# A change to a kernel

A Trainium2 kernel in raw Bass. Each change is traced through the code before it is run; then its result is given, and at the end why.

## The inputs

The reference program's inputs, by name, type and shape:

~~~text
L0_attn_x: float32 [4, 1024, 256]
L0_attn_Wq_down: float32 [256, 1024]
L0_attn_Wk_down: float32 [256, 1024]
L0_attn_Wv_down: float32 [256, 1024]
L0_attn_Wq_up_c: float32 [64, 8]
L0_attn_Wq_up_e: float32 [64, 8]
L0_attn_Wk_up_c: float32 [64, 8]
L0_attn_Wk_up_e: float32 [64, 8]
L0_attn_Wv_up: float32 [64, 16]
L0_attn_Wc: float32 [256, 256]
L0_ffn_gate_weight: float32 [8, 256]
L0_ffn_gate_up_proj: float32 [8, 512, 256]
L0_ffn_down_proj: float32 [8, 256, 256]
L0_ffn_similarity_matrix: float32 [8, 8]
~~~

## The kernel

This version passes the check below. Parts that the changes do not touch are left out, as marked.

~~~python
from contextlib import ExitStack
import numpy as np
import concourse.bass as bass
import concourse.mybir as mybir
F32 = mybir.dt.float32
F32R = mybir.dt.float32r
BF16 = mybir.dt.bfloat16
I32 = mybir.dt.int32
U32 = mybir.dt.uint32
ALU = mybir.AluOpType
ACT = mybir.ActivationFunctionType
AX = mybir.AxisListType
P = 128
EPS = 1e-5
THRESHOLD = 0.7
BIG = 1e30
class Shapes:
    def __init__(self, x, gate_up, H=16):
        self.B, self.T, self.C = x.shape
        self.N = self.B * self.T
        self.NT = self.N // P
        self.E, f2, _ = gate_up.shape
# ... lines 23 to 25 left out
        self.CC = self.C // P
# ... lines 27 to 30 left out
class Seq:
    def __init__(self, engine, sem):
        self.engine, self.sem, self.n = engine, sem, 0
    def then(self, instruction):
# ... lines 35 to 44 stand in the diff
        ps = lambda n, s: ctx.enter_context(nc.psum_tensor(f"{name}_{n}", s, F32))
        room = [0]
# ... lines 47 to 55 stand in the diff
        sim = sb("sim", [P, E, E])
        stats, mv = sb("stats", [P, NT, 6]), sb("mv", [P, NT, 2])
        std, rstd, shift = (sb(n, [P, NT]) for n in ("std", "rstd", "shift"))
        middle = sb("middle", [P, CC, E])
        oh = sb("oh", [P, NT, 2, E], BF16)
        count, carry = sb("count", [P, NT, E], BF16), sb("carry", [P, NQ + 1, G, E], BF16)
        eq, cand, rest = (sb(n, [P, G, E]) for n in ("eq", "cand", "rest"))
        least, top = sb("least", [P, G]), [sb(f"top{k}", [P, NT]) for k in range(2)]
        some, firsts = sb("some", [P, E]), sb("firsts", [P, E])
        mine = sb("mine", [P, G, 2, E])
        rank = sb("rank", [P, NT, 2])
        rank_i, lo_i, hi_i = (sb(n, [P, NT, 2], I32) for n in ("rank_i", "lo_i", "hi_i"))
        lo, hi = sb("lo", [P, NT, 2]), sb("hi", [P, NT, 2])
        begin, begun = xT[0][:, 0, :].rearrange("p (t k e) -> p t k e", k=2, e=E), sb("begun", [P, NT, 2])
        oh_lo = sb("oh_lo", [P, 2 * NT, P], BF16)
# ... lines 71 to 77 stand in the diff
            sb(n, [P, E]) for n in ("primary", "lack", "best", "best_j", "use", "goal", "step"))
# ... lines 79 to 106 stand in the diff
            half = ng // 2
            for i in range(2):
                at = slice(i * half, (i + 1) * half)
                yield stage[e % 2][:, at], [w[:, e * ng + i * half:e * ng + (i + 1) * half] for w in wgu]
# ... lines 111 to 116 stand in the diff
                def weights(e):
                    if e >= 2:
                        sp.wait_ge(wlo_done, 3 * (e - 1))
                    for part, src in ((slice(0, ng), gu_d), (slice(ng, None), dn_d)):
# ... lines 121 to 207 stand in the diff
                                      start=i == 0 and a == 0, stop=i == CH - 1 and a == 7)
# ... lines 209 to 262 stand in the diff
                T = seq.then
                def measure(h):
                    if x_d is not None:
                        dve.wait_ge(x_in[piece(h)], 16)
                    for t in range(W * h, W * h + W):
                        dve.bn_stats(stats[:, t, :], X[:, t, :]).then_inc(stat_done, 1)
# ... lines 269 to 316 stand in the diff
                    m.then_inc(lo_made, 1)
                def block_places(i):
                    if i >= 3:
                        dve.wait_ge(used, i - 2)
                    dve.tensor_tensor(oh_tp[i % 3][:, :, 0, :], iota_b[:, :].unsqueeze(1).to_broadcast([P, 8, NB]),
                                      cols(hi[:, :, :])[:, 8 * i:8 * i + 8].unsqueeze(2).to_broadcast([P, 8, NB]),
                                      ALU.is_equal).then_inc(hi_made, 1)
                by_j = lambda a: a.unsqueeze(1).to_broadcast([P, E, E])
                by_e = lambda a: a.unsqueeze(2).to_broadcast([P, E, E])
                T(dve.memset(carry[:, 0, :, :], 0.0))
# ... lines 327 to 374 stand in the diff
                T(dve.tensor_tensor(simm[:, :, :], simm[:, :, :], by_j(lack[:, :]), ALU.add))
# ... lines 376 to 382 stand in the diff
                T(dve.tensor_tensor(slot_p[:, :], slots_ps[:, 1, :], slot_p[:, :], ALU.mult))
                T(dve.scalar_tensor_tensor(slot_e[:, :], slots_ps[:, 0, :], 0.0, consts["slot_id"][:, :],
                                           ALU.is_equal, ALU.mult))
# ... lines 386 to 394 stand in the diff
                T(dve.tensor_tensor(goal[:, :], best_j[:, :], iota_e[:, :], ALU.subtract))
                T(dve.tensor_tensor(goal[:, :], goal[:, :], use[:, :], ALU.mult))
# ... lines 397 to 405 left out
                dve.wait_ge(odds_done, 1)
# ... lines 407 to 410 left out
def moe(nc, sh, name, X, weight, x_d, out_d, gate_d, sim_d, gu_d, dn_d, xn_d, ys_d, wgu, wdn, consts, out_done, spare, early):
    NT, E, C, F, CC, NB = sh.NT, sh.E, sh.C, sh.F, sh.CC, sh.NB
    ctx = ExitStack()
    with ctx:
        sb = lambda n, s, d=F32: ctx.enter_context(nc.sbuf_tensor(f"{name}_{n}", s, d))
        held = []
        def sem(n):
            held.append(nc.alloc_semaphore(f"{name}_{n}"))
            return held[-1]
# ... lines 420 to 435 stand in the diff
            act_g, h = ([sb1(f"{n}{j}", [P, F]) for j in range(2)] for n in ("act_g", "h"))
            psX, psH = ([ps1(f"{n}{j}", [P, 4, P])[:, 0:CC, :] for j in range(2)] for n in ("psX", "psH"))
            psG, psY = ([ps1(f"{n}{j}", [P, 512]) for j in range(2)] for n in ("psG", "psY"))
            flat = lambda t: t[:, :, :].rearrange("p c n -> p (c n)")
            assert NB % R == 0
            with nc.Block(f"{name}_experts") as block:
# ... lines 442 to 453 stand in the diff
                    def scatter(b):
# ... lines 455 to 462 stand in the diff
                        if b >= 2:
                            scatter(b - 2)
                    for j in range(R):
                        pool.wait_ge(stored[j], 16 * (NB // R))
                @block.tensor
                def _(pe):
# ... lines 469 to 477 left out
                    def turn_x(b):
                        pe.wait_ge(gathered[b % R], 16 * (b // R + 1))
                        for c in range(CC):
                            m = pe.transpose(psX[b % 2][:, c, :], xg[b % R][:, c * P:(c + 1) * P], consts["ident"][:, :])
                        m.then_inc(x_turned, 1)
                    def gate_and_up(b):
# ... lines 484 to 486 left out
                        if b >= 2:
                            pe.wait_ge(h_done, b - 1)
                        three(psG[b % 2][:, :], x_hi[b % 2], x_lo[b % 2], wgu, expert[b] * (CC * 2 * F), 2 * F
                              ).then_inc(gu_done, 1)
                    def turn_h(b):
                        pe.wait_ge(h_done, b + 1)
# ... lines 493 to 558 left out
        with ExitStack() as c1:
# ... lines 560 to 583 left out
            def _(sp):
# ... lines 585 to 591 left out
                for g in range(NG):
                    sp.wait_ge(o_done, W * g + W)
                    sp.dma_start(out_t[:, W * g:W * g + W, :], X[:, W * g:W * g + W, :]).then_inc(out_done, 16)
# ... lines 595 to 597 left out
HALF = 512
SPARE = 9 * 1024
PACKS = ("ke", "ks", "kc", "qe", "qs", "qc")
BASE = {"kc": 0, "ke": 1, "qc": 2, "qe": 3, "ks": 6, "qs": 7}
class AttentionWeights:
    def __init__(self, nc, sh, ctx):
        sb = lambda n, s, d=F32: ctx.enter_context(nc.sbuf_tensor(f"a_{n}", s, d))
        self.scale = float(sh.DH) ** -0.5
# ... lines 606 to 608 left out
        self.high = sb("mask_high", [P, 2, P // 2], BF16)
# ... lines 610 to 617 left out
class Early:
    def __init__(self, nc, sh, ctx, spare, w_d, up_d, wc_d, rope_d):
        self.sh, self.w_d, self.up_d, self.wc_d, self.rope_d = sh, w_d, up_d, wc_d, rope_d
        size = sh.H // 2 * sh.C
        self.down = [spare[:, w * size:(w + 1) * size].rearrange("p (r c) -> p r c", c=sh.C) for w in range(3)]
        at = 3 * size
# ... lines 624 to 628 left out
        sem = lambda n: ctx.enter_context(nc.semaphore(f"early_{n}"))
        self.up_clear, self.up_in, self.wc_in, self.rope_in = (sem(n) for n in ("up_clear", "up_in", "wc_in", "rope_in"))
# ... lines 631 to 640 stand in the diff
        for w in (1, 0, 2):
            for h in range(2):
                at = h * DH
                for piece in self.up_d[w]:
                    width = piece.shape[1]
                    sp.dma_start(self.up[64 * h:64 * h + 64, w, at:at + width], piece).then_inc(self.up_in, 16)
                    at += width
def attention(nc, sh, X, weight, ys_d, early, spare, consts, held):
    with ExitStack() as ctx:
        made = AttentionWeights(nc, sh, ctx)
# ... lines 651 to 659 left out
def project(nc, sh, X, weight, ys_d, VP, QD, KD, made, early, spare, consts, held):
    C, CC, H, DH, T, PR = sh.C, sh.CC, sh.H, sh.DH, sh.T, sh.H // 2
    NG, PER, NP, NF = sh.N // HALF, HALF // P, len(PACKS), 3
    ident, w_eff, w_c = consts["ident"], made.w_eff, made.w_c
    assert PER == 4 and CC == 2
    with ExitStack() as ctx:
        sb = lambda n, s, d=F32: ctx.enter_context(nc.sbuf_tensor(f"p_{n}", s, d))
        sem = lambda n: ctx.enter_context(nc.semaphore(f"p_{n}"))
# ... lines 668 to 670 left out
        stats, mv = two("stats", [P, PER, 6]), two("mv", [P, PER, 2])
        std, rstd, shift = two("std", [P, PER]), two("rstd", [P, PER]), two("shift", [P, PER])
# ... lines 673 to 677 left out
        XN = two("XN", [P, PER, C])
        part0 = two("part0", [P, PER, C])
        yg = [[sb(f"yg{k}{j}", [P, PER, C]) for j in range(NF)] for k in range(2)]
        psT = [ctx.enter_context(nc.psum_tensor(f"p_psT{c}", [P, HALF], F32)) for c in range(CC)]
# ... lines 682 to 685 left out
        ones, mask_made = sem("ones"), sem("mask_made")
        folded, fhi_done, flo_done, w_ready = (sem(n) for n in ("folded", "fhi_done", "flo_done", "w_ready"))
        y_in = [sem(f"y_in{j}") for j in range(NF)]
        part_done, xs_done, x_done, counted, var_done, std_done, rs_done, xn_done, turned, xhi_done, xlo_done = (
            sem(n) for n in ("part_done", "xs_done", "x_done", "counted", "var_done", "std_done", "rs_done", "xn_done",
                             "turned", "xhi_done", "xlo_done"))
        packed, p_read, chi_done, summed, ehi_done, elo_done, v_made, v_out = (
            sem(n) for n in ("packed", "p_read", "chi_done", "summed", "ehi_done", "elo_done", "v_made", "v_out"))
# ... lines 694 to 705 left out
        with nc.Block("project") as block:
# ... lines 707 to 713 left out
                def store(k, g):
                    j, b, at = g % 2, g // 2, (g % 2) * HALF
                    D = KD if k[0] == "k" else QD
                    for part, tile in enumerate((hi, lo)):
                        row = part * DH + (DH // 2 if k[1] == "e" else 0)
                        sp.dma_start(D[b * H:(b + 1) * H, row:row + DH // 2, at:at + HALF],
                                     tile[k][j].bitcast(F32)).then_inc(stored[k][j], 16)
# ... lines 721 to 741 left out
                def turn(g):
                    pe.wait_ge(xn_done, PER * (g + 1))
                    for c in range(CC):
                        if g >= 1:
                            pe.wait_ge(xlo_done, 2 * (g - 1) + c + 1)
                        for t in range(PER):
                            m = pe.transpose(psT[c][:, t * P:(t + 1) * P], XN[g % 2][:, t, c * P:(c + 1) * P], ident[:, :])
                        m.then_inc(turned, 1)
# ... lines 750 to 797 left out
                def deviate(g):
                    act.wait_ge(var_done, PER * (g + 1))
                    if g >= 2:
                        act.wait_ge(rs_done, 2 * (g - 1))
                    act.activation(std[g % 2][:, :], mv[g % 2][:, :, 1], ACT.Sqrt, bias=consts["eps"][:, 0:1]
                                   ).then_inc(std_done, 1)
                def normal(g):
                    act.wait_ge(rs_done, 2 * (g + 1))
                    if g >= 2:
                        act.wait_ge(turned, 2 * (g - 1))
                    for a in range(PER):
                        act.activation(XN[g % 2][:, a, :], X[:, PER * g + a, :], ACT.Identity, bias=shift[g % 2][:, a:a + 1],
                                       scale=rstd[g % 2][:, a:a + 1]).then_inc(xn_done, 1)
                def high(g):
                    for c in range(CC):
                        act.wait_ge(turned, 2 * g + c + 1)
                        if g >= 2:
                            act.wait_ge(v_made, 2 * (g - 1))
                        act.activation(x_hi[g % 2][:, c, :], psT[c][:, :], ACT.Copy).then_inc(xhi_done, 1)
# ... lines 817 to 883 left out
                def invert(g):
                    j = g % 2
                    dve.wait_ge(std_done, g + 1)
                    if g >= 2:
                        dve.wait_ge(xn_done, PER * (g - 1))
                    dve.reciprocal(rstd[j][:, :], std[j][:, :]).then_inc(rs_done, 1)
                    dve.wait_ge(rs_done, 2 * g + 1)
                    dve.scalar_tensor_tensor(shift[j][:, :], mv[j][:, :, 0], -1.0, rstd[j][:, :], ALU.mult, ALU.mult
                                             ).then_inc(rs_done, 1)
# ... lines 893 to 944 left out
            def _(pool):
# ... lines 946 to 966 left out
                Q = P // 2
# ... lines 968 to 997 left out
class Order:
    LEAD = 14
# ... lines 1000 to 1008 left out
        self.G = sh.B * sh.H // 2
        self.n = self.PER * self.G
        assert sh.T == 2 * HALF and HALF == 4 * P
        assert sum(n for f in self.FILLS for _, _, n in f) == self.PER * HALF
# ... lines 1013 to 1023 left out
    def place(self, i, part):
        return sum(self.span(*q)[1] for q in self.STEPS[i][:part])
# ... lines 1026 to 1028 left out
    B, T, CC, H, DH = sh.B, sh.T, sh.CC, sh.H, sh.DH
    PR = H // 2
    order = Order(sh)
    G, L, PER, at_s, at_row = order.G, order.LEAD, order.PER, order.at_s, order.at_row
    Q, K3, NM, NS, NP, NK, LAG = P // 2, 3 * DH, 2, 3, 5, 4, 3
    ident, mask_low, mask_high = consts["ident"], made.low, made.high
    with ExitStack() as ctx:
        sb = lambda n, s, d=F32: ctx.enter_context(nc.sbuf_tensor(f"h_{n}", s, d))
        sem = lambda n: ctx.enter_context(nc.semaphore(f"h_{n}"))
# ... lines 1038 to 1040 left out
        part = [sb(f"part{r}", [P, 2, 2, 4]) for r in range(2)]
        least = [sb(f"least{r}", [P, 2, 8]) for r in range(2)]
        row = [sb(f"row{r}", [16, P], F32R) for r in range(2)]
# ... lines 1044 to 1053 left out
        loaded, ones = ([sem(f"{n}{r}") for r in range(NK)] for n in ("loaded", "ones"))
        moved = [sem(f"moved{r}") for r in range(2)]
# ... lines 1056 to 1064 left out
                def load(p):
                    r = p % NK
                    if p >= NK:
                        sp.wait_ge(s_filled, at_s[PER * (p - NK) + PER - 1] + 2)
                    for h in range(2):
                        k, q = (tile[r][64 * h:64 * h + K3, :].bitcast(F32) for tile in (KT, QT))
                        sp.dma_start(k[0:DH, :], KD[2 * p + h, 0:DH, :]).then_inc(loaded[r], 16)
                        sp.dma_start(k[DH:K3, :], KD[2 * p + h, :, :]).then_inc(loaded[r], 16)
                        sp.dma_start(q[0:2 * DH, :], QD[2 * p + h, :, :]).then_inc(loaded[r], 16)
                        sp.dma_start(q[2 * DH:K3, :], QD[2 * p + h, 0:DH, :]).then_inc(loaded[r], 16)
# ... lines 1075 to 1082 left out
                def store(p):
                    sp.wait_ge(o_read, p + 1)
                    for h in range(2):
                        for z in range(2):
                            j = 2 * h + z
                            sp.dma_start(OD[2 * p + h, :, :].rearrange("d (q z c) -> d q z c", q=2, z=2)[:, :, z, :],
                                         OT[p % 2][32 * j:32 * j + 32, :, :]).then_inc(o_out[p % 2], 16)
# ... lines 1090 to 1179 left out
                def across(p, out):
                    pe.wait_ge(least_done, p + 1)
                    return pe.matmul(out[0:16, 0:P], least[p % 2][:, :, :].rearrange("p h t -> p (h t)"), ident[:, :],
                                     start=True, stop=True)
# ... lines 1184 to 1308 left out
    B, C, CC, T = sh.B, sh.C, sh.CC, sh.T
# ... lines 1310 to 1312 left out
        sb = lambda n, s, d=F32: ctx.enter_context(nc.sbuf_tensor(f"o_{n}", s, d))
        sem = lambda n: ctx.enter_context(nc.semaphore(f"o_{n}"))
        y_hi, y_lo = ([sb(f"{n}{j}", [P, CC, HALF], F32R) for j in range(2)] for n in ("y_hi", "y_lo"))
        psW = [ctx.enter_context(nc.psum_tensor(f"o_psW{j}", [P, 2, C], F32)) for j in range(4)]
        yhi_done, ylo_done, summed, x_done = (sem(n) for n in ("yhi_done", "ylo_done", "summed", "x_done"))
# ... lines 1318 to 1355 left out
    NT, E, NB = sh.NT, sh.E, sh.NB
    sb = lambda n, s, d=F32: ctx.enter_context(nc.sbuf_tensor(n, s, d))
    c = {
        "ident": sb("ident", [P, P]), "ones": sb("ones", [P, P]),
        "iota_e": sb("iota_e", [P, E]), "iota_e8": sb("iota_e8", [P, E]),
        "iota_b": sb("iota_b", [P, NB]), "slot_id": sb("slot_id", [P, NB]),
        "p_idx": sb("p_idx", [P, 1]), "eps": sb("eps", [P, 1]),
        "ones_b": sb("ones_b", [P, P], BF16), "upper_b": sb("upper_b", [P, P], BF16), "iota_fb": sb("iota_fb", [P, P], BF16),
    }
    with nc.semaphore("made") as made, nc.Block("constants") as block:
# ... lines 1366 to 1387 left out
        consts = make_constants(nc, sh, ctx)
        out_done = ctx.enter_context(nc.semaphore("out_done"))
        spare = ctx.enter_context(nc.sbuf_tensor("spare", [P, SPARE], F32))
        early = Early(nc, sh, ctx, spare, (wq_down, wk_down, wv_down), ups, wc, rope)
        X = ctx.enter_context(nc.sbuf_tensor("X", [P, sh.NT, sh.C], F32))
        weight = ctx.enter_context(nc.sbuf_tensor("weight", [P, 2, sh.NT], F32))
# ... lines 1394 to 1414 left out
    sh = Shapes(x, a["ffn_gate_up_proj"])
# ... lines 1416 to 1433 left out
~~~

## The check

Each version is built for the chip and then run in the instruction-level simulator with its race detector on. The run must end, and the outputs must be finite and agree with the reference within bounds. A version can fail by a data race, a semaphore race, a deadlock, NaN or inf, wrong values, a read of memory that it has not written, or a refusal by the build. The simulator fills memory that was never written with NaN and refuses most reads of bytes that still belong to an earlier tile.

## Change 1, to the kernel above

~~~diff
--- before.py
+++ after.py
@@ -35,10 +35,18 @@
         self.n += 1
         instruction.then_inc(self.sem, 1)
         self.engine.wait_ge(self.sem, self.n)
-def gate(nc, sh, name, sem, X, weight, x_d, gate_d, sim_d, gu_d, dn_d, xn_d, wgu, wdn, slot_u, block_expert, spare, consts):
+def gate(nc, sh, name, sem, X, weight, x_d, gate_d, sim_d, gu_d, dn_d, xn_d, wgu, wdn, slot_u, block_expert, spare, consts,
+         xg, gathered):
     NT, E, C, F, CC, NB = sh.NT, sh.E, sh.C, sh.F, sh.CC, sh.NB
-    W, G, RX = 4, 8, 3
-    NH, NQ, CH = NT // W, NT // G, 2 * NT // 8
+    W, RA, RB = 4, 2, 2
+    NH, CH = NT // W, 2 * NT // 8
+    FROM = (0, NT // 2, NT)
+    NQ, G = len(FROM) - 1, NT // 2
+    size = lambda q: FROM[q + 1] - FROM[q]
+    tiles = lambda q: slice(FROM[q], FROM[q + 1])
+    batch_of = lambda t: sum(1 for f in FROM[1:-1] if t >= f)
+    BY_DVE = (NH - 3, NH - 2, NH - 1)
+    BY_ACT = tuple(range(NH - 3))
     ng, nd = CC * 2 * F, CC * C
     with ExitStack() as ctx:
         sb = lambda n, s, d=F32: ctx.enter_context(nc.sbuf_tensor(f"{name}_{n}", s, d))
@@ -47,9 +55,8 @@
         def part(width):
             room[0] += width
             return spare[:, room[0] - width:room[0]]
-        XN = [part(W * C).rearrange("p (t c) -> p t c", c=C) for j in range(RX)]
+        XA, XB = ([part(W * C).rearrange("p (t c) -> p t c", c=C) for j in range(n)] for n in (RA, RB))
         xT = [part(CC * W * P).rearrange("p (c n) -> p c n", c=CC) for j in range(2)]
-        lgT = [part(W * P)[0:E, :] for j in range(2)]
         stage = [part(ng + nd) for j in range(2)]
         assert room[0] <= SPARE
         gate_w = sb("gate", [P, CC, E])
@@ -71,7 +78,7 @@
         oh_tp = [sb(f"oh_tp{j}", [P, 8, 2, NB], BF16) for j in range(3)]
         gap, odds, weigh = sb("gap", [P, NT]), sb("odds", [P, NT]), sb("weigh", [P, NT])
         nblk_i, nblk_j = sb("nblk_i", [P, E], I32), sb("nblk_j", [P, E], I32)
-        blocks, starts, starts_p = (sb(n, [P, E]) for n in ("blocks", "starts", "starts_p"))
+        blocks, starts = (sb(n, [P, E]) for n in ("blocks", "starts"))
         below = sb("below", [P, E, E])
         simm, eqs, moved = (sb(n, [P, E, E]) for n in ("simm", "eqs", "moved"))
         primary, lack, best, best_j, use, goal, step = (
@@ -79,28 +86,27 @@
         started = xT[1][:, :, :].rearrange("p c n -> p (c n)")[:, 0:NB * E].rearrange("p (b e) -> p b e", e=E)
         be_f = sb("be_f", [P, NB])
         slot_p, slot_e, slot_i = sb("slot_p", [P, NB]), sb("slot_e", [P, NB]), sb("slot_i", [P, NB], I32)
-        psT = [ps(f"psT{c}", [P, 512]) for c in range(CC)]
-        psL = ps("psL", [P, 512])
-        logits = [ps(f"logits{j}", [P, 512]) for j in range(2)]
-        psR = [ps(f"psR{j}", [P, 512]) for j in range(2)]
+        psT = [[ps(f"psT{j}{c}", [P, 512]) for c in range(CC)] for j in range(2)]
+        logits = [ps(f"logits{q}", [P, 512]) for q in range(NQ)]
+        psR = ps("psR", [P, 512])
         slots_ps = ps("slots_ps", [P, 2, NB])
+        TOT, ONE = NT * E, NT * E + 64
         gate_in, sim_in = sem("gate_in"), sem("sim_in")
         x_in = [sem(f"x_in{j}") for j in range(5)] if x_d is not None else None
-        xn_out = [sem(f"xn_out{j}") for j in range(RX)]
+        xa_out, xb_out = [sem(f"xa_out{j}") for j in range(RA)], [sem(f"xb_out{j}") for j in range(RB)]
         w_in = [sem(f"w_in{j}") for j in range(2)]
         whi_done, wlo_done = sem("whi_done"), sem("wlo_done")
-        stat_done, var_done, std_done, rs_done, xn_done = (
-            sem(n) for n in ("stat_done", "var_done", "std_done", "rs_done", "xn_done"))
-        turned, xt_done, scored, lgt_done, lg_done, lg_read = (
-            sem(n) for n in ("turned", "xt_done", "scored", "lgt_done", "lg_done", "lg_read"))
-        counted, ranked, placed, gap_done, odds_done, summed, centred = (
-            sem(n) for n in ("counted", "ranked", "placed", "gap_done", "odds_done", "summed", "centred"))
+        stat_done, var_done, std_done, rs_done, xa_done, xb_done = (
+            sem(n) for n in ("stat_done", "var_done", "std_done", "rs_done", "xa_done", "xb_done"))
+        turned, xt_done, scored, counted, ranked, gap_done, odds_done, summed, centred, slots_done = (
+            sem(n) for n in ("turned", "xt_done", "scored", "counted", "ranked", "gap_done", "odds_done", "summed", "centred",
+                             "slots_done"))
         lo_made, hi_made, p_made, used, dvs = (sem(n) for n in ("lo_made", "hi_made", "p_made", "used", "dvs"))
         x_t = x_d.rearrange("(t p) c -> p t c", p=P) if x_d is not None else None
         xn_t = xn_d.rearrange("(t p) c -> p t c", p=P)
         iota_e, iota_e8, iota_b, p_idx, ident = (consts[k] for k in ("iota_e", "iota_e8", "iota_b", "p_idx", "ident"))
-        over_e = lambda a: a.unsqueeze(2).to_broadcast([P, G, E])
-        over_t = lambda a: a.unsqueeze(1).to_broadcast([P, G, E])
+        over_e = lambda a, n: a.unsqueeze(2).to_broadcast([P, n, E])
+        over_t = lambda a, n: a.unsqueeze(1).to_broadcast([P, n, E])
         cols = lambda a: a.rearrange("p t k -> p (t k)")
         ones_b, upper_b, iota_fb = (consts[k] for k in ("ones_b", "upper_b", "iota_fb"))
         def parts(e):
@@ -111,6 +117,12 @@
             yield stage[e % 2][:, ng:], [w[:, e * nd:(e + 1) * nd] for w in wdn]
         def piece(h):
             return h if h < 2 else h // 2 + 1
+        def row(h):
+            if h in BY_ACT:
+                n = BY_ACT.index(h)
+                return XA[n % RA], xa_done, xa_out[n % RA], n // RA, W * (n + 1)
+            n = BY_DVE.index(h)
+            return XB[n % RB], xb_done, xb_out[n % RB], n // RB, W * (n + 1)
         with nc.Block(f"{name}_gate") as block:
             @block.sync
             def _(sp):
@@ -121,87 +133,92 @@
                         sp.dma_start(stage[e % 2][:, part].rearrange("p (c f) -> p c f", c=CC),
                                      src[e, :, :].rearrange("(c p) f -> p c f", p=P)).then_inc(w_in[e % 2], 16)
                 def load(j):
-                    at = slice(W * j, W * j + W) if j < 2 else slice(G * (j - 1), G * j)
-                    sp.dma_start(X[:, at, :], x_t[:, at, :]).then_inc(x_in[j], 16)
+                    at = slice(W * j, W * j + W) if j < 2 else slice(2 * W * (j - 1), 2 * W * j)
+                    if x_d is not None:
+                        sp.dma_start(X[:, at, :], x_t[:, at, :]).then_inc(x_in[j], 16)
                 def store(h):
-                    sp.wait_ge(xn_done, W * (h + 1))
-                    sp.dma_start(xn_t[:, W * h:W * h + W, :], XN[h % RX][:, :, :]).then_inc(xn_out[h % RX], 16)
+                    src, made, landed, _, n = row(h)
+                    sp.wait_ge(made, n)
+                    sp.dma_start(xn_t[:, W * h:W * h + W, :], src[:, :, :]).then_inc(landed, 16)
                 sp.dma_start(gate_w[:, :, :], gate_d.rearrange("(c p) e -> p c e", p=P)).then_inc(gate_in, 16)
-                if x_d is not None:
-                    for j in range(5):
-                        load(j)
+                load(0)
+                load(1)
+                load(2)
                 weights(0)
+                load(3)
+                load(4)
+                weights(1)
                 sp.dma_start(sim[:, :, :], sim_d.unsqueeze(0).to_broadcast([P, E, E])).then_inc(sim_in, 16)
-                weights(1)
-                for h in range(NH):
-                    store(h)
-                    if 1 <= h < E - 1:
-                        weights(h + 1)
-                for j in range(RX):
-                    sp.wait_ge(xn_out[j], 16 * len(range(j, NH, RX)))
+                weights(2)
+                store(BY_DVE[0])
+                store(BY_DVE[1])
+                store(0)
+                weights(3)
+                store(1)
+                weights(4)
+                store(2)
+                store(BY_DVE[2])
+                store(3)
+                weights(5)
+                store(4)
+                weights(6)
+                weights(7)
+                for j in range(RA):
+                    sp.wait_ge(xa_out[j], 16 * len(BY_ACT[j::RA]))
+                for j in range(RB):
+                    sp.wait_ge(xb_out[j], 16 * len(BY_DVE[j::RB]))
             @block.tensor
             def _(pe):
                 def turn(h):
                     if x_d is not None:
                         pe.wait_ge(x_in[piece(h)], 16)
                     for c in range(CC):
-                        if h >= 1:
-                            pe.wait_ge(xt_done, CC * (h - 1) + c + 1)
+                        if h >= 2:
+                            pe.wait_ge(xt_done, CC * (h - 2) + c + 1)
                         for t in range(W):
-                            m = pe.transpose(psT[c][:, t * P:(t + 1) * P], X[:, W * h + t, c * P:(c + 1) * P], ident[:, :])
+                            m = pe.transpose(psT[h % 2][c][:, t * P:(t + 1) * P], X[:, W * h + t, c * P:(c + 1) * P], ident[:, :])
                         m.then_inc(turned, 1)
                 def score(h):
                     pe.wait_ge(xt_done, CC * (h + 1))
-                    if h >= 1:
-                        pe.wait_ge(lgt_done, h)
-                    for c in range(CC):
-                        m = pe.matmul(psL[0:E, :], middle[:, c, :], xT[h % 2][:, c, :], start=c == 0, stop=c == CC - 1)
+                    q = batch_of(W * h)
+                    for t in range(W):
+                        at = (W * h + t - FROM[q]) * E
+                        for c in range(CC):
+                            m = pe.matmul(logits[q][:, at:at + E], xT[h % 2][:, c, t * P:(t + 1) * P], middle[:, c, :],
+                                          start=c == 0, stop=c == CC - 1)
                     m.then_inc(scored, 1)
-                def back(h):
-                    q = h // 2
-                    pe.wait_ge(lgt_done, h + 1)
-                    if q >= 2:
-                        pe.wait_ge(lg_read, q - 1)
-                    for t in range(W):
-                        at = ((h % 2) * W + t) * E
-                        m = pe.transpose(logits[q % 2][:, at:at + E], lgT[h % 2][:, t * P:(t + 1) * P], ident[0:E, 0:E])
-                    m.then_inc(lg_done, 1)
                 def ranks(q):
                     pe.wait_ge(counted, q + 1)
-                    if q >= 2:
-                        pe.wait_ge(placed, q - 1)
-                    out = psR[q % 2]
+                    out, n = psR[:, FROM[q] * E:FROM[q + 1] * E], size(q)
                     flat = lambda a: a.rearrange("p t e -> p (t e)")
-                    pe.matmul(out[:, 0:G * E], upper_b[:, :], flat(count[:, G * q:G * q + G, :]), start=True, stop=False)
-                    for j in range(1, G):
-                        pe.matmul(out[:, j * E:G * E], ones_b[:, :], flat(count[:, G * q:G * q + G - j, :]),
+                    pe.matmul(out, upper_b[:, :], flat(count[:, tiles(q), :]), start=True, stop=False)
+                    for j in range(1, n):
+                        pe.matmul(out[:, j * E:n * E], ones_b[:, :], flat(count[:, FROM[q]:FROM[q + 1] - j, :]),
                                   start=False, stop=False)
-                    m = pe.matmul(out[:, 0:G * E], ones_b[:, :], flat(carry[:, q, :, :]), start=False, stop=True)
+                    m = pe.matmul(out, ones_b[:, :], flat(carry[:, q, 0:n, :]), start=False, stop=True)
                     if q == NQ - 1:
-                        pe.matmul(out[:, G * E:2 * G * E], ones_b[:, :], flat(carry[:, NQ, :, :]), start=True, stop=True)
-                        for i in range(NQ):
-                            m = pe.matmul(out[:, 2 * G * E:3 * G * E], ones_b[:, :], oh[:, G * i:G * i + G, 0, :],
-                                          start=i == 0, stop=i == NQ - 1)
+                        pe.matmul(psR[:, TOT:TOT + E], ones_b[:, :], carry[:, NQ, 0, :], start=True, stop=True)
+                        for i in range(2):
+                            m = pe.matmul(psR[:, ONE:ONE + G * E], ones_b[:, :], oh[:, G * i:G * i + G, 0, :],
+                                          start=i == 0, stop=i == 1)
                     m.then_inc(ranked, 1)
                 pe.wait_ge(gate_in, 16)
                 for c in range(CC):
-                    m = pe.matmul(psR[0][:, 0:E], consts["ones"][:, :], gate_w[:, c, :], start=c == 0, stop=c == CC - 1)
+                    m = pe.matmul(psR[:, 0:E], consts["ones"][:, :], gate_w[:, c, :], start=c == 0, stop=c == CC - 1)
                 m.then_inc(summed, 1)
-                for h in range(NH + 2):
-                    if h < NH:
-                        turn(h)
-                    if h == 1:
-                        pe.wait_ge(centred, 1)
-                    if 1 <= h <= NH:
-                        score(h - 1)
-                    if h >= 2:
-                        back(h - 2)
-                    if h >= 5 and h % 2:
-                        ranks((h - 5) // 2)
-                ranks(NQ - 1)
+                turn(0)
+                turn(1)
+                pe.wait_ge(centred, 1)
+                for h in range(NH):
+                    score(h)
+                    if h + 2 < NH:
+                        turn(h + 2)
+                    if h == NH - 2:
+                        ranks(0)
+                ranks(1)
                 for i in range(CH):
                     pe.wait_ge(p_made, i + 1)
-                    pe.wait_ge(lo_made, (8 * i) // (2 * G) + 1)
+                    pe.wait_ge(lo_made, batch_of(4 * i) + 1)
                     for a in range(8):
                         m = pe.matmul(slots_ps[:, :, :].rearrange("p a b -> p (a b)"), oh_lo[:, 8 * i + a, :],
                                       oh_tp[i % 3][:, a, :, :].rearrange("p a b -> p (a b)"),
@@ -209,54 +226,65 @@
                     m.then_inc(used, 1)
             @block.scalar
             def _(act):
-                def deviate(h):
-                    act.wait_ge(var_done, W * (h + 1))
-                    at = slice(W * h, W * h + W)
-                    act.activation(std[:, at], mv[:, at, 1], ACT.Sqrt, bias=consts["eps"][:, 0:1]).then_inc(std_done, 1)
                 def normal(h):
-                    act.wait_ge(rs_done, 2 * (h + 1))
-                    if h >= RX:
-                        act.wait_ge(xn_out[h % RX], 16 * (h // RX))
+                    dst, made, landed, before, _ = row(h)
+                    if before:
+                        act.wait_ge(landed, 16 * before)
                     for a in range(W):
                         t = W * h + a
-                        act.activation(XN[h % RX][:, a, :], X[:, t, :], ACT.Identity, bias=shift[:, t:t + 1],
-                                       scale=rstd[:, t:t + 1]).then_inc(xn_done, 1)
+                        act.activation(dst[:, a, :], X[:, t, :], ACT.Identity, bias=shift[:, t:t + 1],
+                                       scale=rstd[:, t:t + 1]).then_inc(made, 1)
                 def evacuate(h):
                     for c in range(CC):
                         act.wait_ge(turned, CC * h + c + 1)
                         if h >= 2:
                             act.wait_ge(scored, h - 1)
-                        act.activation(xT[h % 2][:, c, :], psT[c][:, :], ACT.Copy).then_inc(xt_done, 1)
-                def across(h):
-                    act.wait_ge(scored, h + 1)
-                    if h >= 2:
-                        act.wait_ge(lg_done, h - 1)
-                    act.activation(lgT[h % 2][:, :], psL[0:E, :], ACT.Copy).then_inc(lgt_done, 1)
+                        act.activation(xT[h % 2][:, c, :], psT[h % 2][c][:, :], ACT.Copy).then_inc(xt_done, 1)
                 def high(e):
                     act.wait_ge(w_in[e % 2], 32 * (e // 2 + 1))
                     for src, (h, _) in parts(e):
                         act.activation(h, src, ACT.Copy).then_inc(whi_done, 1)
-                for h in range(NH + 2):
-                    if h < NH:
-                        evacuate(h)
-                        deviate(h)
-                    if 1 <= h <= NH:
-                        across(h - 1)
-                        normal(h - 1)
-                    if h >= 2:
-                        high(h - 2)
+                for h in range(NH):
+                    evacuate(h)
+                    if h == 5:
+                        high(0)
+                    if h == 6:
+                        high(1)
+                act.wait_ge(var_done, NT)
+                act.activation(std[:, :], mv[:, :, 1], ACT.Sqrt, bias=consts["eps"][:, 0:1]).then_inc(std_done, 1)
+                act.wait_ge(rs_done, 2)
+                normal(0)
+                high(2)
+                normal(1)
+                normal(2)
+                high(3)
+                normal(3)
+                high(4)
+                normal(4)
                 act.wait_ge(gap_done, 1)
                 act.activation(odds[:, :], gap[:, :], ACT.Exp).then_inc(odds_done, 1)
+                high(5)
                 for i in range(CH):
                     act.wait_ge(hi_made, i + 1)
                     act.activation(oh_tp[i % 3][:, :, 1, :], oh_tp[i % 3][:, :, 0, :], ACT.Copy, scale=p_idx[:, 0:1]
                                    ).then_inc(p_made, 1)
+                    if i == 3:
+                        high(6)
+                high(7)
             @block.gpsimd
             def _(pool):
                 for e in range(E):
                     for n, (src, (h, l)) in enumerate(parts(e)):
                         pool.wait_ge(whi_done, 3 * e + n + 1)
                         pool.tensor_tensor(l, src, h.bitcast(F32), ALU.subtract).then_inc(wlo_done, 1)
+                pool.wait_ge(slots_done, 1)
+                for j in range(RA):
+                    pool.wait_ge(xa_out[j], 16 * len(BY_ACT[j::RA]))
+                for j in range(RB):
+                    pool.wait_ge(xb_out[j], 16 * len(BY_DVE[j::RB]))
+                for b, rows in enumerate(xg):
+                    pool.indirect_dma_start(rows[:, :], None, xn_d[:, :],
+                                            bass.IndirectOffsetOnAxis(ap=slot_u[:, b, 0:1], axis=0)).then_inc(gathered[b], 16)
             @block.vector
             def _(dve):
                 seq = Seq(dve, dvs)
@@ -269,48 +297,53 @@
                     for t in range(W * h, W * h + W):
                         dve.wait_ge(stat_done, t + 1)
                         dve.bn_aggr(mv[:, t, :], stats[:, t, :]).then_inc(var_done, 1)
-                def invert(h):
-                    at = slice(W * h, W * h + W)
-                    dve.wait_ge(std_done, h + 1)
-                    dve.reciprocal(rstd[:, at], std[:, at]).then_inc(rs_done, 1)
-                    dve.wait_ge(rs_done, 2 * h + 1)
-                    dve.scalar_tensor_tensor(shift[:, at], mv[:, at, 0], -1.0, rstd[:, at], ALU.mult, ALU.mult
-                                             ).then_inc(rs_done, 1)
+                def invert():
+                    dve.wait_ge(std_done, 1)
+                    dve.reciprocal(rstd[:, :], std[:, :]).then_inc(rs_done, 1)
+                    dve.wait_ge(rs_done, 1)
+                    dve.scalar_tensor_tensor(shift[:, :], mv[:, :, 0], -1.0, rstd[:, :], ALU.mult, ALU.mult).then_inc(rs_done, 1)
+                    dve.wait_ge(rs_done, 2)
+                def normal(h):
+                    dst, made, landed, before, _ = row(h)
+                    if before:
+                        dve.wait_ge(landed, 16 * before)
+                    for a in range(W):
+                        t = W * h + a
+                        dve.tensor_scalar(dst[:, a, :], X[:, t, :], rstd[:, t:t + 1], shift[:, t:t + 1], ALU.mult, ALU.add
+                                          ).then_inc(made, 1)
                 def choose(q, k, source):
-                    at = slice(G * q, G * q + G)
+                    at, n = tiles(q), size(q)
                     T(dve.tensor_reduce(top[k][:, at], source, AX.X, ALU.max))
-                    T(dve.tensor_tensor(eq[:, :, :], source, over_e(top[k][:, at]), ALU.is_equal))
-                    T(dve.scalar_tensor_tensor(cand[:, :, :], eq[:, :, :], -float(E), over_t(iota_e8[:, :]),
+                    T(dve.tensor_tensor(eq[:, 0:n, :], source, over_e(top[k][:, at], n), ALU.is_equal))
+                    T(dve.scalar_tensor_tensor(cand[:, 0:n, :], eq[:, 0:n, :], -float(E), over_t(iota_e8[:, :], n),
                                                ALU.mult, ALU.add))
-                    T(dve.tensor_reduce(least[:, :], cand[:, :, :], AX.X, ALU.min))
-                    T(dve.tensor_tensor(oh[:, at, k, :], over_t(iota_e[:, :]), over_e(least[:, :]), ALU.is_equal))
+                    T(dve.tensor_reduce(least[:, 0:n], cand[:, 0:n, :], AX.X, ALU.min))
+                    T(dve.tensor_tensor(oh[:, at, k, :], over_t(iota_e[:, :], n), over_e(least[:, 0:n], n), ALU.is_equal))
                 def choices(q):
-                    at = slice(G * q, G * q + G)
-                    lg = logits[q % 2][:, 0:G * E].rearrange("p (t e) -> p t e", e=E)
-                    dve.wait_ge(lg_done, 2 * q + 2)
+                    at, n = tiles(q), size(q)
+                    lg = logits[q][:, 0:n * E].rearrange("p (t e) -> p t e", e=E)
+                    dve.wait_ge(scored, FROM[q + 1] // W)
                     choose(q, 0, lg)
-                    T(dve.scalar_tensor_tensor(rest[:, :, :], oh[:, at, 0, :], -BIG, lg, ALU.mult, ALU.add))
-                    dve.engine_nop().then_inc(lg_read, 1)
-                    choose(q, 1, rest[:, :, :])
+                    T(dve.scalar_tensor_tensor(rest[:, 0:n, :], oh[:, at, 0, :], -BIG, lg, ALU.mult, ALU.add))
+                    choose(q, 1, rest[:, 0:n, :])
                     c = count[:, at, :]
                     T(dve.tensor_tensor(c, oh[:, at, 0, :], oh[:, at, 1, :], ALU.add))
                     T(dve.tensor_reduce(some[:, :], c.rearrange("p t e -> p e t"), AX.X, ALU.add))
-                    T(dve.tensor_tensor(carry[:, q + 1, :, :], carry[:, q, :, :], over_t(some[:, :]), ALU.add))
+                    T(dve.tensor_tensor(carry[:, q + 1, :, :], carry[:, q, :, :], over_t(some[:, :], G), ALU.add))
                     dve.engine_nop().then_inc(counted, 1)
                 def place(q):
-                    at = slice(G * q, G * q + G)
-                    r = psR[q % 2][:, 0:G * E].rearrange("p (t e) -> p t e", e=E).unsqueeze(2).to_broadcast([P, G, 2, E])
+                    at, n = tiles(q), size(q)
+                    r = psR[:, FROM[q] * E:FROM[q + 1] * E].rearrange("p (t e) -> p t e", e=E)
                     dve.wait_ge(ranked, q + 1)
-                    T(dve.tensor_tensor(mine[:, :, :, :], oh[:, at, :, :], r, ALU.mult))
-                    dve.engine_nop().then_inc(placed, 1)
-                    T(dve.tensor_reduce(rank[:, at, :], mine[:, :, :, :], AX.X, ALU.add))
+                    T(dve.tensor_tensor(mine[:, 0:n, :, :], oh[:, at, :, :], r.unsqueeze(2).to_broadcast([P, n, 2, E]), ALU.mult))
+                    T(dve.tensor_reduce(rank[:, at, :], mine[:, 0:n, :, :], AX.X, ALU.add))
                     T(dve.tensor_copy(rank_i[:, at, :], rank[:, at, :]))
                     dve.tensor_single_scalar(hi_i[:, at, :], rank_i[:, at, :], 7, ALU.arith_shift_right)
                     T(dve.tensor_single_scalar(lo_i[:, at, :], rank_i[:, at, :], P - 1, ALU.bitwise_and))
                     dve.tensor_copy(hi[:, at, :], hi_i[:, at, :])
                     T(dve.tensor_copy(lo[:, at, :], lo_i[:, at, :]))
                 def low_places(q):
-                    for t in range(G * q, G * q + G):
+                    for t in range(FROM[q], FROM[q + 1]):
                         for k in range(2):
                             m = dve.tensor_scalar(oh_lo[:, 2 * t + k, :], iota_fb[:, :], lo[:, t, k:k + 1],
                                                   float(sh.Y0 // P + t + NT * k), ALU.is_equal, ALU.mult)
@@ -327,48 +360,41 @@
                 T(dve.tensor_tensor(below[:, :, :], by_e(iota_e[:, :]), by_j(iota_e[:, :]), ALU.is_gt))
                 dve.wait_ge(summed, 1)
                 dve.wait_ge(gate_in, 16)
-                dve.scalar_tensor_tensor(middle[:, :, :], psR[0][:, 0:E].unsqueeze(1).to_broadcast([P, CC, E]), -1.0 / C,
+                dve.scalar_tensor_tensor(middle[:, :, :], psR[:, 0:E].unsqueeze(1).to_broadcast([P, CC, E]), -1.0 / C,
                                          gate_w[:, :, :], ALU.mult, ALU.add).then_inc(centred, 1)
-                for h in range(NH + 1):
-                    if h < NH:
-                        measure(h)
-                    if h >= 1:
-                        invert(h - 1)
-                    if h == 4:
-                        choices(0)
+                for h in range(6):
+                    measure(h)
+                choices(0)
+                measure(6)
+                measure(7)
                 choices(1)
+                invert()
+                normal(BY_DVE[0])
+                normal(BY_DVE[1])
+                T(dve.tensor_tensor(gap[:, :], top[1][:, :], top[0][:, :], ALU.subtract))
+                dve.tensor_tensor(gap[:, :], gap[:, :], rstd[:, :], ALU.mult).then_inc(gap_done, 1)
                 place(0)
                 low_places(0)
-                choices(2)
-                place(1)
-                low_places(1)
-                choices(3)
-                T(dve.tensor_tensor(gap[:, :], top[1][:, :], top[0][:, :], ALU.subtract))
-                dve.tensor_tensor(gap[:, :], gap[:, :], rstd[:, :], ALU.mult).then_inc(gap_done, 1)
-                place(2)
-                low_places(2)
                 dve.wait_ge(ranked, NQ)
-                totals = psR[(NQ - 1) % 2][:, G * E:G * E + E]
-                T(dve.tensor_scalar(nblk_i[:, :], totals, float(P - 1), None, ALU.add))
+                T(dve.tensor_scalar(nblk_i[:, :], psR[:, TOT:TOT + E], float(P - 1), None, ALU.add))
                 T(dve.tensor_single_scalar(nblk_j[:, :], nblk_i[:, :], 7, ALU.arith_shift_right))
                 T(dve.tensor_copy(blocks[:, :], nblk_j[:, :]))
                 T(dve.tensor_tensor(eqs[:, :, :], below[:, :, :], by_j(blocks[:, :]), ALU.mult))
                 T(dve.tensor_reduce(starts[:, :], eqs[:, :, :], AX.X, ALU.add))
-                place(NQ - 1)
+                place(1)
                 T(dve.tensor_tensor(begin[:, :, :, :].rearrange("p t k e -> p (t k) e"),
                                     oh[:, :, :, :].rearrange("p t k e -> p (t k) e"),
                                     starts[:, :].unsqueeze(1).to_broadcast([P, 2 * NT, E]), ALU.mult))
                 T(dve.tensor_reduce(begun[:, :, :], begin[:, :, :, :], AX.X, ALU.add))
                 T(dve.tensor_tensor(hi[:, :, :], hi[:, :, :], begun[:, :, :], ALU.add))
-                block_places(0)
-                block_places(1)
-                block_places(2)
-                low_places(NQ - 1)
+                for i in range(3):
+                    block_places(i)
+                normal(BY_DVE[2])
+                low_places(1)
                 for i in range(3, CH):
                     block_places(i)
                 dve.wait_ge(sim_in, 16)
-                T(dve.tensor_reduce(firsts[:, :], psR[(NQ - 1) % 2][:, 2 * G * E:3 * G * E].rearrange("p (t e) -> p e t", e=E),
-                                    AX.X, ALU.add))
+                T(dve.tensor_reduce(firsts[:, :], psR[:, ONE:ONE + G * E].rearrange("p (t e) -> p e t", e=E), AX.X, ALU.add))
                 T(dve.tensor_scalar(primary[:, :], firsts[:, :], 0.0, None, ALU.is_gt))
                 T(dve.tensor_scalar(lack[:, :], primary[:, :], BIG, -BIG, ALU.mult, ALU.add))
                 T(dve.tensor_tensor(simm[:, :, :], sim[:, :, :], by_j(primary[:, :]), ALU.mult))
@@ -376,7 +402,6 @@
                 T(dve.tensor_reduce(best[:, :], simm[:, :, :], AX.X, ALU.max))
                 T(dve.tensor_tensor(eqs[:, :, :], simm[:, :, :], by_e(best[:, :]), ALU.is_equal))
                 T(dve.scalar_tensor_tensor(moved[:, :, :], eqs[:, :, :], -float(E), by_j(iota_e8[:, :]), ALU.mult, ALU.add))
-                T(dve.tensor_reduce(best_j[:, :], moved[:, :, :], AX.X, ALU.min))
                 dve.wait_ge(used, CH)
                 T(dve.tensor_scalar(slot_p[:, :], slots_ps[:, 0, :], 1.0, None, ALU.max))
                 T(dve.reciprocal(slot_p[:, :], slot_p[:, :]))
@@ -386,9 +411,10 @@
                 T(dve.scalar_tensor_tensor(slot_p[:, :], slots_ps[:, 0, :], float(P), slot_p[:, :], ALU.mult, ALU.add))
                 T(dve.tensor_tensor(slot_p[:, :], slot_p[:, :], slot_e[:, :], ALU.add))
                 T(dve.tensor_copy(slot_i[:, :], slot_p[:, :]))
+                T(dve.tensor_single_scalar(slot_i[:, :], slot_i[:, :], sh.N - 1, ALU.bitwise_and))
+                dve.tensor_copy(slot_u[:, :, 0], slot_i[:, :]).then_inc(slots_done, 1)
                 T(dve.tensor_copy(slot_u[:, :, 1], slot_p[:, :]))
-                T(dve.tensor_single_scalar(slot_i[:, :], slot_i[:, :], sh.N - 1, ALU.bitwise_and))
-                T(dve.tensor_copy(slot_u[:, :, 0], slot_i[:, :]))
+                T(dve.tensor_reduce(best_j[:, :], moved[:, :, :], AX.X, ALU.min))
                 T(dve.tensor_scalar(use[:, :], best[:, :], THRESHOLD, None, ALU.is_ge))
                 T(dve.tensor_scalar(primary[:, :], primary[:, :], -1.0, 1.0, ALU.mult, ALU.add))
                 T(dve.tensor_tensor(use[:, :], use[:, :], primary[:, :], ALU.mult))
@@ -420,16 +446,17 @@
         slot_u = sb("slot_u", [P, NB, 2], U32)
         block_expert = sb("block_expert", [P, NB], I32)
         R = 4
+        xg = [sb(f"xg{j}", [P, C]) for j in range(R)]
         x_turned, xhi_done, xlo_done, gu_done, silu_done, h_done, h_turned, hhi_done, hlo_done, y_done, y_copied = (
             sem(n) for n in ("x_turned", "xhi_done", "xlo_done", "gu_done", "silu_done", "h_done", "h_turned",
                              "hhi_done", "hlo_done", "y_done", "y_copied"))
         gathered, stored = ([sem(f"{n}{j}") for j in range(R)] for n in ("gathered", "stored"))
-        gate(nc, sh, name, sem, X, weight, x_d, gate_d, sim_d, gu_d, dn_d, xn_d, wgu, wdn, slot_u, block_expert, spare, consts)
+        gate(nc, sh, name, sem, X, weight, x_d, gate_d, sim_d, gu_d, dn_d, xn_d, wgu, wdn, slot_u, block_expert, spare, consts,
+             xg, gathered)
         with ExitStack() as c1:
             sb1 = lambda n, s, d=F32: c1.enter_context(nc.sbuf_tensor(f"{name}_{n}", s, d))
             ps1 = lambda n, s, d=F32: c1.enter_context(nc.psum_tensor(f"{name}_{n}", s, d))
             sem1 = lambda n: c1.enter_context(nc.semaphore(f"{name}_{n}"))
-            xg = [sb1(f"xg{j}", [P, C]) for j in range(R)]
             y = [sb1(f"y{j}", [P, C]) for j in range(R)]
             x_hi, x_lo, h_hi, h_lo = ([sb1(f"{n}{j}", [P, CC, P], F32R) for j in range(2)]
                                       for n in ("x_hi", "x_lo", "h_hi", "h_lo"))
@@ -442,12 +469,11 @@
                 if early is not None:
                     @block.sync
                     def _(sp):
-                        early.load(sp)
+                        early.load(sp, h_done)
                 @block.gpsimd
                 def _(pool):
                     def gather(b):
-                        if b >= R:
-                            pool.wait_ge(x_turned, b - R + 1)
+                        pool.wait_ge(x_turned, b - R + 1)
                         pool.indirect_dma_start(xg[b % R][:, :], None, xn_d[:, :],
                                                 bass.IndirectOffsetOnAxis(ap=slot_u[:, b, 0:1], axis=0)
                                                 ).then_inc(gathered[b % R], 16)
@@ -455,8 +481,6 @@
                         pool.wait_ge(y_copied, b + 1)
                         pool.indirect_dma_start(ys_d[:, :], bass.IndirectOffsetOnAxis(ap=slot_u[:, b, 1:2], axis=0),
                                                 y[b % R][:, :], None).then_inc(stored[b % R], 16)
-                    for b in range(R):
-                        gather(b)
                     for b in range(NB + 2):
                         if b + R < NB:
                             gather(b + R)
@@ -631,10 +655,12 @@
         self.down_in = [sem(f"down_in{w}") for w in range(3)]
     def clear(self, dve):
         dve.memset(self.up[:, :, :], 0.0).then_inc(self.up_clear, 1)
-    def load(self, sp):
+    def load(self, sp, passed):
         DH = self.sh.DH
-        for w in (1, 0, 2):
+        for n, w in enumerate((1, 0, 2)):
+            sp.wait_ge(passed, 4 * n + 4)
             sp.dma_start(self.down[w][:, :, :], self.w_d[w].rearrange("(r p) c -> p r c", p=P)).then_inc(self.down_in[w], 16)
+        sp.wait_ge(passed, 16)
         sp.dma_start(self.rope[:, :, :], self.rope_d.rearrange("a p t -> p a t")).then_inc(self.rope_in, 16)
         sp.dma_start(self.wc[:, :, :], self.wc_d.rearrange("(c p) n -> p c n", p=P)).then_inc(self.wc_in, 16)
         sp.wait_ge(self.up_clear, 1)
~~~

### Trace

1. Hunks in order.
- `gate` gains `xg, gathered`. Batches become two, with `FROM` = (0,16,32) and G=16. `BY_ACT` is groups 0-4, `BY_DVE` is 5-7.
- Spare: XN[3] and lgT[2] become XA[2] and XB[2].
- PSUM: psT doubles to four banks, psL is removed, `logits` holds two, `psR` becomes one bank, `slots_ps` stays.
- Semaphores: `xa_*`, `xb_*` and `slots_done` are new. `lgt_done`, `lg_done`, `lg_read` and `placed` are gone.
- SP, PE, ACT and DVE orders are rewritten. Pool issues the first four gathers inside the gate.
- `xg` moves to the outer scope. `Early.load` waits on `h_done`.

2. Sizes. The old batches (G=8, `NQ` four) give NT=32. CC=2 gives C=256, E=8 follows from the later sums, and `psG` of 512 columns for 2F gives F=256. Spare in floats: XA 2048, XB 2048, xT 2048, stage 2*(1024+512)=3072, total 9216. SPARE is 9*1024=9216, so the assert holds. PSUM: 4+2+1+1 = 8 banks. `psR` uses 0:256 for ranks, 256:264 for totals, and 320:448 for firsts, inside 512. SBUF grows by `xg` at 4 KiB per partition during the gate and small G-sized tiles. The whole total cannot be formed from the printed lines.

3. PE start. The column sum writes `psR[:, 0:E]` and DVE reads it after `summed`. `ranks(0)` comes after `centred`. turn(0) and turn(1) need no wait. turn(2) needs `xt_done` 1, and the last one, turn(7), waits for 2*5+c+1. evacuate(2) waits `scored` 1, and score(0) precedes turn(2). There is no cycle here.

4. Scores. For h=0, `logits[0]` gets columns 0:32. h=3 ends at 128, and h=4 starts `logits[1]` at 0. Each t is a closed pair, start at c=0 and stop at c=1. Clearing the bank's written bits with the next t's start leaves finished data intact, as the Trainium skill states for PSUM. `choices(0)` waits `scored` 4 while PE moves on to the other bank. `choices(1)` waits for 8, after which nothing writes `logits`. No conflict.

5. Rank values. For q=1, `out` is columns 128:256. The first matmul covers all 128, then j=1..15 add shifted counts, and `carry[:, 1, 0:16, :]` closes. Counts reach at most 32 per partition in carry, exact in bf16. Totals use carry[2]. Firsts are two accumulating matmuls over tiles 0-15 and 16-31, opened after the other groups have ended. The values are right.

6. Who orders the `psR` accesses? PE at h=6 issues `ranks(0)`, after `counted` 1. Later `ranks(1)` has only `pe.wait_ge(counted, q + 1)`, that is counted>=2. The old `pe.wait_ge(placed, q - 1)` and the alternate bank are gone. DVE raises `counted` to 2 at the end of `choices(1)`. It then runs `invert()`, two normals and the gap, and only then `place(0)`. That waits `ranked` 1 and reads `psR[:, 0:128]` in the `mine` product. `ranked` is already 1 from batch 0, so this wait says nothing about `ranks(1)`.

7. Might something else order that pair? `invert` waits `std_done`, which ACT raises after `var_done` 32 and its evacuations. Those follow turned 16 and scored 6, all before `ranks(1)`. `normal(5)` and `normal(6)` have before=0. Thus no edge runs from the end of `ranks(1)` to `place(0)`, nor from `place(0)` to its start. The columns are disjoint (0:128 read; 128:264 and 320:448 written), but the bank and the four quadrants are the same. The Trainium skill's PSUM page says a TensorE write and a VectorE read of one bank and quadrant collide even at disjoint columns, and asks for a guard by bank. This is an unordered bank conflict.

8. `place(1)` and the totals read only after `ranked` 2, when PE has finished with `psR`. `firsts` likewise. The conflict is limited to `place(0)`.

9. Row buffers. ACT slots: group 0 in XA0, 1 in XA1, 2 in XA0 after xa_out[0]>=16, 3 after xa_out[1]>=16, 4 after xa_out[0]>=32. DVE: 5 in XB0, 6 in XB1, 7 in XB0 after xb_out[0]>=16. Each reuse waits for the landing, so no two DMAs in flight share a semaphore. Final counts of 3, 2, 2 and 1 DMAs match the slices.

10. Deadlock? SP: weights(2) needs wlo 3 from high(0), issued at h=5. Stores 5, 6 and 0 need `invert`. weights(3) needs 6. weights(4) needs 9 from high(2), which ACT runs after normal(0). store(2) needs normal(2), which needs store(0). store(7) needs DVE past `place(1)` and three block_places, none of which waits on SP. weights(7) needs 18 from high(5), whose weights are already issued. high(6) at i=3 needs weights(6), queued behind store(4) and wlo 15, satisfied by high(4). PE's i=4 needs lo_made 2, and `low_places(1)` precedes block_places(3), which waits `used` 1. The queue drains.

11. Early gathers. Pool waits `slots_done` and every store semaphore, so both indices and rows have landed. `slot_u[:, :, 1]` is written meanwhile, in other bytes than the index column. `gather(b+4)` waits `x_turned` b+1, after PE consumed the first fill of that buffer, so `gathered` counts stay serial.

12. Remaining. `begin` in xT[0] takes 512 floats and is written after scored 8. Moving the `best_j` reduction keeps `moved` intact in the printed lines; lines 386-394 show partly. `Early.load` waits at most `h_done` 16, below NB. DVE `tensor_scalar` takes two fp32 pointer scalars, legal in dtype.

13. Weighing. Everything but one pair is closed. The pair is PE's `ranks(1)` against DVE's `place(0)` on the single `psR` bank, with the removed `placed` wait and the second bank as the lost protection. The missing order exists on every schedule, though the actual overlap depends on time. A detector that looks only at bytes would see disjoint columns and let it pass; that is the main uncertainty. The forecast is a race report on `psR`.

Verdict before the run: it fails with a data race (chance of passing: 42 in 100).

### Result

The version failed with a data race.

~~~text
PsumBankConflict: PSUM bank conflict (core 0): DVE READ(m1_psR) and the earlier PE WRITE(m1_psR) both use PSUM bank 6, partitions 0-31, and nothing orders them: the earlier instruction is PE instruction #167 and engine DVE is only synchronized with PE instructions through #147.
Prior Instruction I-330 :  PE Matmult out=[dt.float32@m1_psR_set+320:[[512, 128], [1, 128]]] in=[dt.bfloat16@m1_oh_set+256:[[512, 128], [16, 16], [1, 8]], dt.bfloat16@ones_b_set:[[128, 128], [1, 128]]] start_tensor_calc=False stop_tensor_calc=True tile_size=(128, 128) tile_position=(0, 0)  update:S[m1_ranked]++1
Current Instruction I-790 : DVE TensorTensor wait:S[m1_ranked]>=1 out=[dt.float32@m1_mine_set:[[256, 128], [1, 256]]] in=[dt.bfloat16@m1_oh_set:[[512, 128], [1, 256]], dt.float32@m1_psR_set:[[512, 128], [8, 16], [0, 2], [1, 8]]] op=AluOpType.mult  update:S[m1_dvs]++1
~~~

## Trying a fix

Step 6 found this: PE #167 is I-330, the last of the 20 matmuls of `ranks(1)`, and #147 ends `ranks(0)`. I-790 is the `mine` product, waiting only `ranked` 1. `place(0)` must follow all of `ranks(1)`; waiting for `NQ` needs no new semaphore.

~~~diff
--- before.py
+++ after.py
@@ -335,5 +335,5 @@
                     at, n = tiles(q), size(q)
                     r = psR[:, FROM[q] * E:FROM[q + 1] * E].rearrange("p (t e) -> p t e", e=E)
-                    dve.wait_ge(ranked, q + 1)
+                    dve.wait_ge(ranked, NQ)
                     T(dve.tensor_tensor(mine[:, 0:n, :, :], oh[:, at, :, :], r.unsqueeze(2).to_broadcast([P, n, 2, E]), ALU.mult))
                     T(dve.tensor_reduce(rank[:, at, :], mine[:, 0:n, :, :], AX.X, ALU.add))
~~~

With `ranked` at 2, every PE write to `psR` precedes the `mine` product. No cycle arises: `ranks(1)` needs only `counted` 2, raised in `choices(1)` before `place(0)`, and PE reaches it without waiting for a placement. Columns 0:128 survive, because the later matmuls write other columns. No space or count changes. The other PSUM banks have guards in the printed lines; a hidden fault in the gathers or the left-out lines is the remaining risk. Chance of passing: 85 in 100.

The patched version passed the check.

The run confirms the order that the try supplies: `place(0)` waits for `ranked` at `NQ`. The patched version was not run on a chip. It cures the fault and gives up the overlap of `low_places(0)` and the rest of `place(0)` with `ranks(1)`. Two readings are wrong. "#147 ends `ranks(0)`": 2+64+64+17 = 147 ends `score(7)`, known through `scored` 8. "must follow all of `ranks(1)`": holding `ranks(1)` until `place(0)` has read would also do.

## Why change 1 failed

The rule that decides is order by bank and quadrant, not by address; the Trainium skill's PSUM page gives it. In the passing kernel `psR[q % 2]` put batches 0 and 1 in different banks, and `pe.wait_ge(placed, q - 1)` guarded reuse from batch 2 on. That page says an actual overlap raises `PSUM_COLLISION` and colliding readers mostly get wrong data, so on a chip the ranks can come out wrong (not run).

The trace in hindsight. The forecast of a race on `psR` was right. Step 6 decided it, with step 7 showing that no other edge orders the pair. The result settles the doubt in step 13 about "a detector that looks only at bytes": this checker works by bank and partitions. The patched version keeps the buffers, stores and gathers of steps 9 to 11, and its pass supports their closing in the simulator. Step 13 counts the removed `placed` wait as lost protection of this pair; that wait stood under `if q >= 2:`, so for batches 0 and 1 only the second bank protected it. In step 3, "turn(0) and turn(1) need no wait" holds for `xt_done` alone: where `x_d` is given, `turn` first waits for `x_in`. Step 12 says that lines 386-394 show partly; they stand whole in the diff, and no line between the old and the new place of the `best_j` reduction writes `moved`. Its bound by NB rests on left-out lines.

To carry over. When a change merges alternating PSUM banks into one, check that every later TensorE write is ordered against the earlier batch's reader in the same bank and quadrant, even where their columns are disjoint.
